# A change to a kernel

A Trainium2 kernel in raw Bass. Each change is traced through the code before it is run; then its result is given, and at the end why.

## The inputs

From the reference program:

~~~python
kernel_name = 'mk_dlrm_tower_d1_rec_r8_1ddd2b'
~~~

The reference program's inputs, by name, type and shape:

~~~text
dense_ctx: float32 [512, 16]
ids: int32 [512, 39]
tbl_0: float32 [1000, 16]
tbl_1: float32 [1250, 16]
tbl_2: float32 [1250, 16]
tbl_3: float32 [12500, 16]
tbl_4: float32 [125000, 16]
tbl_5: float32 [12500, 16]
tbl_6: float32 [1250, 16]
tbl_7: float32 [125000, 16]
tbl_8: float32 [1250, 16]
tbl_9: float32 [12500, 16]
tbl_10: float32 [1000, 16]
tbl_11: float32 [12500, 16]
tbl_12: float32 [1250, 16]
tbl_13: float32 [12500, 16]
tbl_14: float32 [1250, 16]
tbl_15: float32 [12500, 16]
tbl_16: float32 [125000, 16]
tbl_17: float32 [12500, 16]
tbl_18: float32 [125000, 16]
tbl_19: float32 [12500, 16]
tbl_20: float32 [125000, 16]
tbl_21: float32 [1000, 16]
tbl_22: float32 [12500, 16]
tbl_23: float32 [12500, 16]
tbl_24: float32 [1250, 16]
tbl_25: float32 [1000, 16]
tbl_26: float32 [125000, 16]
tbl_27: float32 [1250, 16]
tbl_28: float32 [125000, 16]
tbl_29: float32 [12500, 16]
tbl_30: float32 [1000, 16]
tbl_31: float32 [1250, 16]
tbl_32: float32 [1000, 16]
tbl_33: float32 [1250, 16]
tbl_34: float32 [125000, 16]
tbl_35: float32 [1000, 16]
tbl_36: float32 [1000, 16]
tbl_37: float32 [1250, 16]
tbl_38: float32 [1250, 16]
W_top1: float32 [400, 512]
b_top1: float32 [512]
W_top2: float32 [512, 256]
b_top2: float32 [256]
W_top3: float32 [256, 1]
L0_rec_f0: float32 [1521, 128]
L0_rec_f1: float32 [4992, 128]
L0_rec_f2: float32 [4992, 128]
~~~

## The kernel

This version passes the check below. Lines that stand in the diff are not repeated here, as marked.

~~~python
import concourse.bass as bass
from concourse import mybir
from contextlib import ExitStack
F0, D, MAPS = 39, 16, 128
B, CB, SB = 512, 32, 8
CHUNKS = B // CB
# ... lines 7 to 14 stand in the diff
FG = (F0 + 3) // 4
FG_ROWS = [32 * min(4, F0 - 4 * i) for i in range(FG)]
GG = MAPS // 32
# ... lines 18 to 42 stand in the diff
        def sb(name, shape, dt=fp32):
            return ctx.enter_context(nc.sbuf_tensor(name, shape, dt))
        def bank(name):
            return ctx.enter_context(nc.psum_tensor(name, [128, 512], fp32))
# ... lines 47 to 53 stand in the diff
        w0_sb = sb("w0_sb", [3 * F0, T0, MAPS])
        w1_hi = sb("w1_hi", [128, FG * GG, MAPS], f32r)
        w1_lo = sb("w1_lo", [128, FG * GG, MAPS], f32r)
        w2_sb = sb("w2_sb", [128, F0, MAPS])
        wt1_sb = sb("wt1_sb", [128, 3, H1])
        wt1d_sb = sb("wt1d_sb", [D, H1])
        wt2_sb = sb("wt2_sb", [128, H1 // 128, H2])
        wt3_sb = sb("wt3_sb", [128, H2 // 128])
# ... lines 62 to 73 stand in the diff
        x1_rep = sb("x1_rep", [128, 2, GG, COLS])
        z_sb = sb("z_sb", [128, RING, 2, COLS])
        z_hi = sb("z_hi", [128, RING, 2, COLS], f32r)
        z_lo = sb("z_lo", [128, RING, 2, COLS], f32r)
        x2_sb = sb("x2_sb", [128, COLS])
        x2t_sb = sb("x2t_sb", [128, 2, 128 + F0 + 1])
        diag_sb = sb("diag_sb", [128, 2, SB, F0 + 1])
        s_sb = sb("s_sb", [128, FG * GG, BT])
        out0 = sb("out0", [128, BT])
        out2 = sb("out2", [128, BT])
        h1_sb = sb("h1_sb", [128, H1 // 128, BT])
        h2_sb = sb("h2_sb", [128, H2 // 128, BT])
        y_sb = sb("y_sb", [1, B])
        w0_raw = z_sb[0:3 * F0, :, :, :].rearrange("p r j c -> p (r j c)")
        w0a_raw = w0_raw[:, 0:T0 * MAPS].rearrange("p (t m) -> p t m", t=T0)
        w0b_raw = w0_raw[:, T0 * MAPS:2 * T0 * MAPS].rearrange("p (t m) -> p t m", t=T0)
        rep_ps = [bank("rep_ps0"), bank("rep_ps1")]
        pair_ps = bank("pair_ps")
        x1_ps = bank("x1_ps")
        x2_ps = [bank("x2_ps0"), bank("x2_ps1")]
        turn_ps = bank("turn_ps")
        s_ps = bank("s_ps")
        first_banks = [pair_ps, s_ps, x2_ps[0], x2_ps[1]]
        consts_in = sem("consts_in")
        ids_in = sem("ids_in")
        w0_in = sem("w0_in")
        w1_in = sem("w1_in")
# ... lines 101 to 114 stand in the diff
        z0_ready = sem("z0_ready")
        x1_done = sem("x1_done")
        x1_ready = sem("x1_ready")
        x1_spread = [[sem(f"x1_spread{p}{jp}") for jp in range(2)] for p in range(2)]
        rep_done = sem("rep_done")
        z_ready = sem("z_ready")
        z_hi_ready = sem("z_hi_ready")
        z_lo_pool = sem("z_lo_pool")
        z_lo_dve = sem("z_lo_dve")
        l1_done = sem("l1_done")
        x2_ready = sem("x2_ready")
        sum0_done = sem("sum0_done")
        x2t_done = sem("x2t_done")
        x2t_ready = sem("x2t_ready")
        diag_ready = sem("diag_ready")
        s_done = sem("s_done")
        s_ready = sem("s_ready")
        out2_done = sem("out2_done")
        out2_ready = sem("out2_ready")
        h1_done = sem("h1_done")
        h1_ready = sem("h1_ready")
        h2_done = sem("h2_done")
        h2_ready = sem("h2_ready")
        y_done = sem("y_done")
        y_ready = sem("y_ready")
        y_stored = sem("y_stored")
        def on_pool(n):
            return n % HALVES in POOL_LO[n // HALVES % PER_BT]
        per_tile = {pool_has: sum(on_pool(n) == pool_has for n in range(HALVES * PER_BT)) for pool_has in (True, False)}
        def wait_z_lo(eng, t, n):
            mine = on_pool(n)
            whole = n // (HALVES * PER_BT)
            count = per_tile[mine] * whole + sum(on_pool(i) == mine for i in range(n - whole * HALVES * PER_BT + 1))
            eng.wait_ge(z_lo_pool if mine else z_lo_dve, per_tile[mine] * t + count)
        LATE = 8
        SPREADS = 16 * 2 * 4
        def exists(t, k):
            return not isinstance(t, int) or 0 <= 4 * t + k < CHUNKS
        def slots(eng, one, first=None):
            one(0, -2)
            if first:
                first()
            one(0, -1)
            one(0, 0)
            with eng.Fori(0, B // BT - 1) as t:
                for k in range(1, PER_BT + 1):
                    one(t, k)
            for k in range(1, PER_BT + 1):
                one(B // BT - 1, k)
        block = ctx.enter_context(nc.Block())
        @block.sync
        def _(sp):
            sp.dma_start(sel_sb[:, :], sel.bitcast(bf16)).then_inc(consts_in, 16)
            sp.dma_start(eye_sb[:, :], eye_mask).then_inc(consts_in, 16)
            sp.dma_start(w0a_raw, w0a).then_inc(w0_in, 16)
            sp.dma_start(w0b_raw, w0b).then_inc(w0_in, 16)
            sp.dma_start(s_sb[:, :, :], w1).then_inc(w1_in, 16)
            sp.dma_start(w2_sb[:, :, :], w2).then_inc(late_in, 16)
            sp.dma_start(wt1_sb[:, :, :], wt1).then_inc(late_in, 16)
            sp.dma_start(wt1d_sb[:, :], wt1d).then_inc(late_in, 16)
            sp.dma_start(wt2_sb[:, :, :], wt2).then_inc(late_in, 16)
            sp.dma_start(wt3_sb[:, :], wt3).then_inc(late_in, 16)
            sp.dma_start(bt1_sb[:, :], bt1).then_inc(late_in, 16)
            sp.dma_start(bt2_sb[:, :], bt2).then_inc(late_in, 16)
            sp.dma_start(dense_sb[:, :], dense_t).then_inc(late_in, 16)
            def slot(t, k):
                n = k + 1
                if exists(t, n):
                    sp.wait_ge(x1_ready, 4 * t + n + 1)
                    for j in range(GG):
                        for r in range(4):
                            sp.dma_start(x1_rep[32 * r:32 * r + 32, n % 2, j, :],
                                         x1_sb[32 * j:32 * j + 32, n % 2, :]).then_inc(x1_spread[n % 2][j // 2], 16)
            slots(sp, slot)
            sp.wait_ge(y_ready, B // BT)
            sp.dma_start(y, y_sb[:, :]).then_inc(y_stored, 16)
            sp.wait_ge(y_stored, 16)
# ... lines 192 to 220 stand in the diff
                        nc.gpsimd.tensor_tensor(
                            diag_sb[:, s % 2, :, :],
                            x2t_sb[:, s % 2, 128:].rearrange("p (a f) -> p a f", a=1).broadcast_to([128, SB, F0 + 1]),
                            mask.rearrange("p (b a) -> p b a", a=1).broadcast_to([128, SB, F0 + 1]),
                            ALU.mult).then_inc(diag_ready, 1)
                    n = HALVES * k + h + AHEAD_POOL
                    if exists(t, k + (h + AHEAD_POOL) // HALVES) and on_pool(n):
                        pool.wait_ge(z_hi_ready, HALVES * 4 * t + n + 1)
                        if not isinstance(t, int) or HALVES * 4 * t + n >= RING:
                            pool.wait_ge(l1_done, HALVES * 4 * t + n + 1 - RING)
# ... lines 231 to 241 stand in the diff
            act.wait_ge(w1_in, 16)
            nc.scalar.activation(w1_hi[:, :, :], s_sb[:, :, :], ACT.Copy).then_inc(w1_hi_ready, 1)
            def slot(t, k):
                for h in range(HALVES):
                    if h == 0 and exists(t, k - 1):
                        act.wait_ge(l1_done, HALVES * 4 * t + HALVES * k)
                        nc.scalar.activation(x2_sb[:, :], x2_ps[(k - 1) % 2][:, :], ACT.Copy).then_inc(x2_ready, 1)
                    if h in TURNED_AT and exists(t, k - 1):
                        s = TURNED_AT.index(h)
                        act.wait_ge(x2t_done, SUBS * 4 * t + SUBS * (k - 1) + s + 1)
                        nc.scalar.activation(x2t_sb[:, s % 2, 0:128 + F0], turn_ps[:, 0:128 + F0], ACT.Copy)\
                            .then_inc(x2t_ready, 1)
                    if h in S_COPY_AT and exists(t, k - 1):
                        s = S_COPY_AT.index(h)
                        act.wait_ge(s_done, SUBS * 4 * t + SUBS * (k - 1) + s + 1)
                        at = (k - 1) % PER_BT * CB + s * SB
                        nc.scalar.activation(s_sb[:, 0:F0 + 1, at:at + SB].rearrange("p f b -> p b f"),
                                             s_ps[:, 0:SB * (F0 + 1)].rearrange("p (b f) -> p b f", b=SB),
                                             ACT.Copy).then_inc(s_ready, 1)
                    if h == X1_AT[-1] and exists(t, k + 1):
                        act.wait_ge(x1_done, 4 * t + k + 2)
                        if not isinstance(t, int) or 4 * t + k + 1 >= 2:
                            for jp in range(2):
# ... lines 265 to 276 stand in the diff
                    if k == PER_BT and h == OUT2_AT[-1] + 1:
                        act.wait_ge(out2_done, t + 1)
                        nc.scalar.activation(out2[:, :], s_ps[:, 0:BT], ACT.Copy).then_inc(out2_ready, 1)
                    if k == PER_BT and h == H1_AT + 1:
                        act.wait_ge(late_in, 16 * LATE)
                        act.wait_ge(h1_done, t + 1)
                        for m in range(H1 // 128):
                            last = nc.scalar.activation(h1_sb[:, m, :], turn_ps[:, m * BT:(m + 1) * BT], ACT.Relu,
                                                        bias=bt1_sb[:, m:m + 1])
                        last.then_inc(h1_ready, 1)
                    if k == PER_BT and h == H2_AT + 1:
                        act.wait_ge(h2_done, t + 1)
                        for m in range(H2 // 128):
                            last = nc.scalar.activation(h2_sb[:, m, :], s_ps[:, m * BT:(m + 1) * BT], ACT.Relu,
                                                        bias=bt2_sb[:, m:m + 1])
                        last.then_inc(h2_ready, 1)
                    n = HALVES * k + h + AHEAD_Z
                    if exists(t, k + (h + AHEAD_Z) // HALVES):
                        act.wait_ge(z_ready, HALVES * 4 * t + n + 1)
                        if not isinstance(t, int) or HALVES * 4 * t + n >= RING:
                            act.wait_ge(l1_done, HALVES * 4 * t + n + 1 - RING)
                        nc.scalar.activation(z_hi[:, n % RING, :, :], z_sb[:, n % RING, :, :],
                                             ACT.Copy).then_inc(z_hi_ready, 1)
                if k == PER_BT:
                    act.wait_ge(y_done, t + 1)
                    row = t * BT if isinstance(t, int) else act.snap(t * BT)
                    nc.scalar.activation(y_sb[:, bass.ds(row, BT)], turn_ps[0:1, 0:BT], ACT.Copy).then_inc(y_ready, 1)
            slots(act, slot)
        @block.vector
        def _(dve):
            dve.wait_ge(w0_in, 32)
            nc.vector.tensor_tensor(w0_sb[:, :, :], w0a_raw, w0b_raw, ALU.add).then_inc(w0_ready, 1)
            dve.wait_ge(w1_hi_ready, 1)
# ... lines 310 to 331 stand in the diff
                for h in range(HALVES):
                    if exists(t, k + (h + AHEAD_Z) // HALVES):
                        n = HALVES * k + h + AHEAD_Z
                        i, jp = n % HALVES // 2, n % 2
                        dve.wait_ge(rep_done, FG * 4 * t + n // 2 + 1)
                        if n % HALVES < 2:
                            at = k + 1
                            dve.wait_ge(x1_spread[at % 2][jp], SPREADS * (2 * t) + SPREADS * (at // 2 + 1))
                        if not isinstance(t, int) or HALVES * 4 * t + n >= RING:
                            dve.wait_ge(z_hi_ready, HALVES * 4 * t + n + 1 - RING)
                            wait_z_lo(dve, t, n - RING)
                        nc.vector.tensor_tensor(
                            z_sb[:, n % RING, :, :],
                            rep_ps[n // 2 % 2][:, :].rearrange("p (a c) -> p a c", a=1).broadcast_to([128, 2, COLS]),
                            x1_rep[:, n // HALVES % 2, 2 * jp:2 * jp + 2, :],
                            ALU.mult).then_inc(z_ready, 1)
                    if h in PAIR_AT and k != -1 and exists(t, k + 1):
                        i = PAIR_AT.index(h)
                        rows = T0_ROWS[i]
                        dve.wait_ge(pair_done, T0 * 4 * t + T0 * (k + 1) + i + 1)
                        nc.vector.tensor_tensor(z0_sb[0:rows, :], pair_ps[0:rows, :], a_sb[0:rows, :],
                                                ALU.mult).then_inc(z0_ready, 1)
                    n = HALVES * k + h + AHEAD_DVE
                    if exists(t, k + (h + AHEAD_DVE) // HALVES) and not on_pool(n):
                        dve.wait_ge(z_hi_ready, HALVES * 4 * t + n + 1)
                        if not isinstance(t, int) or HALVES * 4 * t + n >= RING:
                            dve.wait_ge(l1_done, HALVES * 4 * t + n + 1 - RING)
                        nc.vector.tensor_tensor(z_lo[:, n % RING, :, :], z_sb[:, n % RING, :, :],
                                                z_hi[:, n % RING, :, :].bitcast(fp32),
                                                ALU.subtract).then_inc(z_lo_dve, 1)
                    if h == 3 and exists(t, k - 1):
                        at = (k - 1) % PER_BT * CB
                        dve.wait_ge(x1_ready, 4 * t + k)
                        nc.vector.tensor_reduce(
# ... lines 366 to 373 stand in the diff
                for i, rows in enumerate(T0_ROWS):
                    dve.wait_ge(pair_done, i + 1)
                    nc.vector.tensor_tensor(z_sb[0:rows, i // 2, i % 2, :], first_banks[i % 4][0:rows, :],
                                            a_sb[0:rows, :], ALU.mult).then_inc(z0_ready, 1)
            slots(dve, slot, first_pairs)
        @block.tensor
        def _(pe):
            pe.wait_ge(consts_in, 32)
# ... lines 382 to 396 stand in the diff
                        rows = T0_ROWS[q]
                        pe.wait_ge(z0_ready, T0 * 4 * t + T0 * (k + 1) + q + 1)
                        if q == 0:
                            pe.wait_ge(x1_ready, 4 * t + k + 1)
                        mm = nc.tensor.matmul(x1_ps[:, :], w0_sb[0:rows, q, :], z0_sb[0:rows, :],
                                              start=(q == 0), stop=(q == T0 - 1))
                        if q == T0 - 1:
                            mm.then_inc(x1_done, 1)
                    if h in PAIR_AT and k != -1 and exists(t, k + 1):
                        q = PAIR_AT.index(h)
                        rows = T0_ROWS[q]
# ... lines 408 to 440 stand in the diff
                        q = OUT2_AT.index(h)
                        if q == 0:
                            pe.wait_ge(late_in, 16 * LATE)
                            pe.wait_ge(s_ready, SUBS * 4 * t + SUBS * PER_BT)
                        for f in range(F0 * q // len(OUT2_AT), F0 * (q + 1) // len(OUT2_AT)):
                            mm = nc.tensor.matmul(s_ps[:, 0:BT], w2_sb[:, f, :], s_sb[:, f, :],
                                                  start=(f == 0), stop=(f == F0 - 1))
                        if f == F0 - 1:
                            mm.then_inc(out2_done, 1)
                    if k == PER_BT and h == H1_AT:
# ... lines 451 to 457 stand in the diff
                            nc.tensor.matmul(to, wt1_sb[:, 0, cols], out0[:, :], start=True, stop=False)
                            nc.tensor.matmul(to, wt1_sb[:, 1, cols], s_sb[:, F0, :], start=False, stop=False)
                            nc.tensor.matmul(to, wt1_sb[:, 2, cols], out2[:, :], start=False, stop=False)
                            mm = nc.tensor.matmul(to, wt1d_sb[:, cols], dense_sb[:, bass.ds(t * BT, BT)],
                                                  start=False, stop=True)
                        mm.then_inc(h1_done, 1)
                    if k == PER_BT and h == H2_AT:
                        pe.wait_ge(h1_ready, t + 1)
                        for m in range(H2 // 128):
                            for q in range(H1 // 128):
                                mm = nc.tensor.matmul(s_ps[:, m * BT:(m + 1) * BT], wt2_sb[:, q, m * 128:(m + 1) * 128],
                                                      h1_sb[:, q, :], start=(q == 0), stop=(q == H1 // 128 - 1))
                        mm.then_inc(h2_done, 1)
                    if k == PER_BT and h == Y_AT:
                        pe.wait_ge(h2_ready, t + 1)
                        for q in range(H2 // 128):
                            mm = nc.tensor.matmul(turn_ps[0:1, 0:BT], wt3_sb[:, q:q + 1], h2_sb[:, q, :],
                                                  start=(q == 0), stop=(q == H2 // 128 - 1))
                        mm.then_inc(y_done, 1)
                    if exists(t, k):
                        n = HALVES * k + h
                        if n == 0 and isinstance(t, int) and t == 0:
                            pe.wait_ge(w1_lo_ready, 1)
                        wait_z_lo(pe, t, n)
                        rows = FG_ROWS[i]
                        for jj in range(2):
                            w = GG * i + 2 * (h % 2) + jj
                            acc = x2_ps[k % 2][:, :]
                            hi, lo = z_hi[0:rows, n % RING, jj, :], z_lo[0:rows, n % RING, jj, :]
                            nc.tensor.matmul(acc, w1_hi[0:rows, w, :], hi, start=(w == 0), stop=False)
                            nc.tensor.matmul(acc, w1_hi[0:rows, w, :], lo, start=False, stop=False)
                            mm = nc.tensor.matmul(acc, w1_lo[0:rows, w, :], hi, start=False,
                                                  stop=(w == FG * GG - 1))
                        mm.then_inc(l1_done, 1)
                    if h in S_AT and exists(t, k - 1):
                        s = S_AT.index(h)
                        pe.wait_ge(diag_ready, SUBS * 4 * t + SUBS * (k - 1) + s + 1)
                        if s > 0:
                            pe.wait_ge(s_ready, SUBS * 4 * t + SUBS * (k - 1) + s)
                        nc.tensor.matmul(s_ps[:, 0:SB * (F0 + 1)], x2t_sb[:, s % 2, 0:128],
                                         diag_sb[:, s % 2, :, :].rearrange("p b f -> p (b f)"),
                                         start=True, stop=True).then_inc(s_done, 1)
            def first_pairs():
                def select(i):
# ... lines 502 to 508 stand in the diff
                    select(i)
                pe.wait_ge(w0_ready, 1)
                for i, rows in enumerate(T0_ROWS):
                    pe.wait_ge(z0_ready, i + 1)
                    mm = nc.tensor.matmul(x1_ps[:, :], w0_sb[0:rows, i, :], z_sb[0:rows, i // 2, i % 2, :],
                                          start=(i == 0), stop=(i == T0 - 1))
                    if i + 4 < T0:
                        select(i + 4)
                mm.then_inc(x1_done, 1)
            slots(pe, slot, first_pairs)
def constants():
    import numpy as np
    one = 0x3F80
# ... lines 522 to 535 stand in the diff
    eye_mask[np.arange(128), 128 + np.arange(128) % SB] = 1
    return sel, eye_mask
def kernel(dense_ctx, ids, W_top1, b_top1, W_top2, b_top2, W_top3, L0_rec_f0, L0_rec_f1, L0_rec_f2, **tables):
    import numpy as np
    import concourse.bacc as bacc
    from concourse.bass_utils import run_bass_kernel_spmd
    sel, eye_mask = constants()
    f = np.arange(F0)
    def pair_rows(w, mirrored):
        out = np.zeros((3 * F0, T0, MAPS), np.float32)
        for s in range(1 if mirrored else 0, SHIFTS):
            g = (f + s) % F0
            out[s % 3 * F0 + f, s // 3] = w[g * F0 + f if mirrored else f * F0 + g]
        return out
# ... lines 550 to 558 stand in the diff
        "w2": f2.reshape(F0, MAPS, MAPS).transpose(1, 0, 2),
        "wt1": np.asarray(W_top1)[0:3 * MAPS].reshape(3, MAPS, H1).transpose(1, 0, 2),
        "wt1d": np.asarray(W_top1)[3 * MAPS:],
        "wt2": np.asarray(W_top2).reshape(H1 // 128, 128, H2).transpose(1, 0, 2),
        "wt3": np.asarray(W_top3).reshape(H2 // 128, 128).T,
        "bt1": np.asarray(b_top1).reshape(H1 // 128, 128).T,
        "bt2": np.asarray(b_top2).reshape(H2 // 128, 128).T,
# ... lines 566 to 578 stand in the diff
    return r.results[0]["out_y"].reshape(B, 1)
~~~

## The check

Each version is built for the chip and then run in the instruction-level simulator with its race detector on. The run must end, and the outputs must be finite and agree with the reference within bounds. A version can fail by a data race, a semaphore race, a deadlock, NaN or inf, wrong values, a read of memory that it has not written, or a refusal by the build. The simulator fills memory that was never written with NaN and refuses most reads of bytes that still belong to an earlier tile.

## Change 1, to the kernel above

~~~diff
--- before.py
+++ after.py
@@ -7,8 +7,9 @@
 COLS = CB * D
 SUBS = CB // SB
 BT, PER_BT = 128, 128 // CB
+PAIR, PAIRS = 2 * CB, B // (2 * CB)
 PARTS = 3
-XR = PARTS * F0
+FH, XH = (F0 + 1) // 2, 64
 SHIFTS = (F0 + 1) // 2
 T0 = (SHIFTS + 2) // 3
 T0_ROWS = [min(3, SHIFTS - 3 * t) * F0 for t in range(T0)]
@@ -18,25 +19,23 @@
 HALVES = 2 * FG
 RING = 4
 H1, H2 = 512, 256
-POOL_LO = [(0, 1, 3, 4, 6, 7, 9, 11, 12, 14, 15, 16, 18, 19), (3, 5, 8, 11, 13, 15, 18),
-           (1, 3, 6, 8, 10, 12, 14, 16, 18), (0, 2, 3, 5, 6, 8, 9, 11, 12, 14, 15, 17, 18)]
-GATHER_PARTS = 32
+POOL_LO = [(0, 1, 3, 4, 6, 7, 9, 10, 12, 13, 15, 16, 18, 19), (1, 3, 5, 8, 10, 12, 14, 16, 18),
+           (0, 1, 3, 4, 6, 7, 9, 10, 12, 13, 15, 16, 18, 19), (1, 3, 5, 8, 10, 12, 14, 16, 18)]
+GATHER_STEPS = 24
 AHEAD_Z, AHEAD_POOL, AHEAD_DVE = 3, 2, 1
 PAIR_AT = (0, 1, 3, 4, 5, 7, 8)
 X1_AT = (1, 3, 4, 5, 7, 8, 9)
 TURN_AT, TURNED_AT, S_AT, S_COPY_AT = ([base + 2 * s for s in range(SUBS)] for base in (1, 2, 3, 4))
 OUT2_AT, H1_AT, H2_AT, Y_AT = (11, 12, 13), 15, 17, 19
-def x0_turn_at(k):
-    return 17 if k % PER_BT == 2 else 12
-def split_at(step):
-    return 12 + step
+SPLIT_AT = (5, 6, 7, 8)
+X0_TURN_AT = (10, 12)
 SEL_A = 0
 SEL_B = SEL_A + 3 * F0
 SEL_F = SEL_B + T0 * 3 * F0
 SEL_3 = SEL_F + FG * 128
 IDB = SEL_3 + F0 + 1
 SEL_COLS = IDB + 128
-def dlrm_tower(nc, dense_t, ids, tables, w0a, w0b, w1, w2, wt1, wt1d, wt2, wt3, bt1, bt2, sel, eye_mask, y):
+def dlrm_tower(nc, dense_t, ids, first_rows, tables, w0a, w0b, w1, w2, wt1, wt1d, wt2, wt3, bt1, bt2, sel, eye_mask, y):
     fp32, bf16, f32r, i32 = mybir.dt.float32, mybir.dt.bfloat16, mybir.dt.float32r, mybir.dt.int32
     ALU, ACT, AX = mybir.AluOpType, mybir.ActivationFunctionType, mybir.AxisListType
     with ExitStack() as ctx:
@@ -47,7 +46,7 @@
         def sem(name):
             return ctx.enter_context(nc.semaphore(name))
         sel_sb = sb("sel_sb", [128, SEL_COLS], bf16)
-        sel_a = sel_sb[0:XR, SEL_A:SEL_A + 3 * F0]
+        sel_a = sel_sb[:, SEL_A:SEL_A + 3 * F0]
         eye_sb = sb("eye_sb", [128, 128 + SB])
         eye = eye_sb[:, 0:128]
         mask = eye_sb[:, 128:128 + SB]
@@ -62,12 +61,13 @@
         bt1_sb = sb("bt1_sb", [128, H1 // 128])
         bt2_sb = sb("bt2_sb", [128, H2 // 128])
         dense_sb = sb("dense_sb", [D, B])
-        ids_sb = sb("ids_sb", [128, B // BT, F0], i32)
-        ids_now = sb("ids_now", [128, F0], i32)
-        e_sb = sb("e_sb", [128, F0, D])
-        e_rest = sb("e_rest", [128, D, F0])
-        e_parts = sb("e_parts", [128, D, PARTS, F0], bf16)
-        x0t = sb("x0t", [XR, 4, COLS], bf16)
+        ids_sb = sb("ids_sb", [128, PAIRS, FH], i32)
+        first_rows_sb = sb("first_rows_sb", [128, 1, FH], i32)
+        ids_now = sb("ids_now", [128, 1, FH], i32)
+        e_sb = sb("e_sb", [128, FH, D])
+        e_rest = sb("e_rest", [128, D, FH])
+        e_parts = sb("e_parts", [128, D, XH], bf16)
+        x0t = sb("x0t", [128, 4, COLS], bf16)
         a_sb = sb("a_sb", [3 * F0, COLS])
         z0_sb = sb("z0_sb", [3 * F0, COLS])
         x1_sb = sb("x1_sb", [128, 2, COLS])
@@ -101,14 +101,14 @@
         late_in = sem("late_in")
         ids_moved = sem("ids_moved")
         e_in = sem("e_in")
+        e_step = sem("e_step")
         e_split = sem("e_split")
-        e_step = sem("e_step")
+        turned = sem("turned")
+        x0t_ready = sem("x0t_ready")
         w0_ready = sem("w0_ready")
         w1_hi_ready = sem("w1_hi_ready")
         w1_lo_ready = sem("w1_lo_ready")
-        ones_ready = sem("ones_ready")
-        turned = sem("turned")
-        x0t_ready = sem("x0t_ready")
+        pads_ready = sem("pads_ready")
         a_done = sem("a_done")
         a_ready = sem("a_ready")
         pair_done = sem("pair_done")
@@ -192,29 +192,33 @@
         @block.gpsimd
         def _(pool):
             pool.dma_start(ids_sb[:, :, :], ids).then_inc(ids_in, 16)
-            pool.wait_ge(ids_in, 16)
-            def gather(t, part):
-                if part == 0:
-                    if not isinstance(t, int) or t > 0:
-                        pool.wait_ge(e_in, 16 * F0 * t)
-                        pool.wait_ge(e_split, t)
-                    nc.gpsimd.tensor_copy(ids_now[:, :], ids_sb[:, bass.ds(t, 1), :].rearrange("p a f -> p (a f)"))\
-                        .then_inc(ids_moved, 1)
+            pool.dma_start(first_rows_sb[:, :, :], first_rows).then_inc(ids_in, 16)
+            nc.gpsimd.memset(e_sb[:, FH - 1, :], 0.0).then_inc(pads_ready, 1)
+            nc.gpsimd.memset(e_parts[:, :, PARTS * FH:], 0.0).then_inc(pads_ready, 1)
+            for half in range(2):
+                nc.gpsimd.memset(x2t_sb[:, half, 128 + F0:], 1.0).then_inc(pads_ready, 1)
+            pool.wait_ge(ids_in, 32)
+            def gather(pair, step):
+                if step == 0:
+                    if not isinstance(pair, int) or pair > 0:
+                        pool.wait_ge(e_split, pair)
+                    nc.gpsimd.tensor_tensor(ids_now[:, :, :], ids_sb[:, bass.ds(pair, 1), :],
+                                            first_rows_sb[:, :, :], ALU.add).then_inc(ids_moved, 1)
                     return
-                for f in range(F0 * (part - 1) // (GATHER_PARTS - 1), F0 * part // (GATHER_PARTS - 1)):
+                for i in range(FH * (step - 1) // (GATHER_STEPS - 1), FH * step // (GATHER_STEPS - 1)):
+                    rows = 128 if FH + i < F0 else XH
                     pool.indirect_dma_start(
-                        out=e_sb[:, f, :], out_offset=None, in_=tables[f],
-                        in_offset=bass.IndirectOffsetOnAxis(ap=ids_now[:, f:f + 1], axis=0)).then_inc(e_in, 16)
+                        out=e_sb[0:rows, i, :], out_offset=None, in_=tables,
+                        in_offset=bass.IndirectOffsetOnAxis(ap=ids_now[0:rows, 0, i:i + 1], axis=0)).then_inc(e_in, 16)
             gather(0, 0)
-            for half in range(2):
-                nc.gpsimd.memset(x2t_sb[:, half, 128 + F0:], 1.0).then_inc(ones_ready, 1)
+            pool.wait_ge(pads_ready, 4)
             pool.wait_ge(ids_moved, 1)
-            for part in range(1, GATHER_PARTS):
-                gather(0, part)
+            for step in range(1, GATHER_STEPS):
+                gather(0, step)
             def slot(t, k):
                 for h in range(HALVES):
-                    if k == 1 and h == 1 and exists(t, PER_BT):
-                        pool.wait_ge(ids_moved, t + 2)
+                    if k % 2 == 1 and h == 1 and exists(t, k + 3):
+                        pool.wait_ge(ids_moved, 2 * t + (k + 3) // 2 + 1)
                     if h in S_AT and exists(t, k - 1):
                         s = S_AT.index(h)
                         pool.wait_ge(x2t_ready, SUBS * 4 * t + SUBS * (k - 1) + s + 1)
@@ -231,11 +235,10 @@
                         nc.gpsimd.tensor_tensor(z_lo[:, n % RING, :, :], z_sb[:, n % RING, :, :],
                                                 z_hi[:, n % RING, :, :].bitcast(fp32),
                                                 ALU.subtract).then_inc(z_lo_pool, 1)
-                    if k == 1 and exists(t, PER_BT):
-                        gather(t + 1, h)
-                    if k == 2 and h < GATHER_PARTS - HALVES and exists(t, PER_BT):
-                        gather(t + 1, HALVES + h)
-            pool.wait_ge(ones_ready, 2)
+                    if k % 2 == 1 and exists(t, k + 3):
+                        gather(2 * t + (k + 3) // 2, h)
+                    if k % 2 == 0 and k > -2 and h < GATHER_STEPS - HALVES and exists(t, k + 2):
+                        gather(2 * t + (k + 2) // 2, HALVES + h)
             slots(pool, slot)
         @block.scalar
         def _(act):
@@ -265,12 +268,16 @@
                                 act.wait_ge(x1_spread[(k + 1) % 2][jp], SPREADS * (2 * t) + SPREADS * ((k + 1) // 2))
                             act.wait_ge(sum0_done, 4 * t + k)
                         nc.scalar.activation(x1_sb[:, (k + 1) % 2, :], x1_ps[:, :], ACT.Copy).then_inc(x1_ready, 1)
-                    if h == x0_turn_at(k) + 1 and exists(t, k + 2):
-                        act.wait_ge(turned, 4 * t + k + 3)
-                        nc.scalar.activation(
-                            x0t[:, (k + 2) % 4, :].rearrange("p (s d b) -> p d s b", s=SUBS, d=D),
-                            turn_ps[0:XR, :].rearrange("p (d s b) -> p d s b", d=D, s=SUBS),
-                            ACT.Copy).then_inc(x0t_ready, 1)
+                    if k % 2 == 0 and h - 1 in X0_TURN_AT and exists(t, k + 2):
+                        part = X0_TURN_AT.index(h - 1)
+                        act.wait_ge(turned, 4 * t + k + 2 + part + 1)
+                        for q in range(2):
+                            last = nc.scalar.activation(
+                                x0t[:, (k + 2 + q) % 4, :].rearrange("p (s d b) -> p d s b", s=SUBS, d=D)
+                                [:, D // 2 * part:D // 2 * (part + 1), :, :],
+                                turn_ps[:, :].rearrange("p (d q s b) -> p d q s b", d=D // 2, q=2, s=SUBS)
+                                [:, :, q, :, :], ACT.Copy)
+                        last.then_inc(x0t_ready, 1)
                     if h == 19 and exists(t, k + 2):
                         act.wait_ge(a_done, 4 * t + k + 3)
                         nc.scalar.activation(a_sb[:, :], pair_ps[0:3 * F0, :], ACT.Copy).then_inc(a_ready, 1)
@@ -310,22 +317,24 @@
             nc.vector.tensor_tensor(w1_lo[:, :, :], s_sb[:, :, :], w1_hi[:, :, :].bitcast(fp32),
                                     ALU.subtract).then_inc(w1_lo_ready, 1)
             e_df = e_sb[:, :, :].rearrange("p f d -> p d f")
-            def split(t, step):
+            def split(pair, step):
+                def part(i):
+                    return e_parts[:, :, FH * i:FH * (i + 1)]
                 if step == 0:
-                    dve.wait_ge(e_in, 16 * F0 * t + 16 * F0)
-                    if not isinstance(t, int) or t > 0:
-                        dve.wait_ge(turned, 4 * t)
-                    nc.vector.tensor_copy(e_parts[:, :, 0, :], e_df).then_inc(e_step, 1)
-                    dve.wait_ge(e_step, 3 * t + 1)
+                    dve.wait_ge(e_in, 16 * FH * pair + 16 * FH)
+                    if not isinstance(pair, int) or pair > 0:
+                        dve.wait_ge(turned, 2 * pair)
+                    nc.vector.tensor_copy(part(0), e_df).then_inc(e_step, 1)
+                    dve.wait_ge(e_step, 3 * pair + 1)
                 if step == 1:
-                    nc.vector.tensor_tensor(e_rest[:, :, :], e_df, e_parts[:, :, 0, :], ALU.subtract).then_inc(e_step, 1)
-                    dve.wait_ge(e_step, 3 * t + 2)
+                    nc.vector.tensor_tensor(e_rest[:, :, :], e_df, part(0), ALU.subtract).then_inc(e_step, 1)
+                    dve.wait_ge(e_step, 3 * pair + 2)
                 if step == 2:
-                    nc.vector.tensor_copy(e_parts[:, :, 1, :], e_rest[:, :, :]).then_inc(e_step, 1)
-                    dve.wait_ge(e_step, 3 * t + 3)
+                    nc.vector.tensor_copy(part(1), e_rest[:, :, :]).then_inc(e_step, 1)
+                    dve.wait_ge(e_step, 3 * pair + 3)
                 if step == 3:
-                    nc.vector.tensor_tensor(e_parts[:, :, 2, :], e_rest[:, :, :], e_parts[:, :, 1, :],
-                                            ALU.subtract).then_inc(e_split, 1)
+                    nc.vector.tensor_tensor(part(2), e_rest[:, :, :], part(1), ALU.subtract).then_inc(e_split, 1)
+            dve.wait_ge(pads_ready, 4)
             for step in range(4):
                 split(0, step)
             def slot(t, k):
@@ -366,8 +375,8 @@
                             out0[:, at:at + CB].rearrange("p (s b) -> p s b", s=SUBS),
                             x1_sb[:, (k - 1) % 2, :].rearrange("p (s d b) -> p s b d", s=SUBS, d=D),
                             axis=AX.X, op=ALU.add).then_inc(sum0_done, 1)
-                    if k == 2 and exists(t, PER_BT) and split_at(0) <= h <= split_at(3):
-                        split(t + 1, h - split_at(0))
+                    if k % 2 == 0 and k > -2 and h in SPLIT_AT and exists(t, k + 2):
+                        split(2 * t + (k + 2) // 2, SPLIT_AT.index(h))
             def first_pairs():
                 dve.wait_ge(w0_ready, 1)
                 dve.wait_ge(a_ready, 1)
@@ -382,15 +391,22 @@
             def slot(t, k):
                 for h in range(HALVES):
                     i = h // 2
+                    turns_x0 = k % 2 == 0 and h in X0_TURN_AT and exists(t, k + 2)
+                    if turns_x0 and h == X0_TURN_AT[0]:
+                        pe.wait_ge(e_split, 2 * t + (k + 2) // 2 + 1)
+                        if exists(t, k - 1):
+                            pe.wait_ge(x2t_ready, SUBS * 4 * t + SUBS * k)
+                    if turns_x0 and h == X0_TURN_AT[1]:
+                        pe.wait_ge(x0t_ready, 4 * t + k + 3)
                     if h % 2 == 0 and exists(t, k + (i + 2) // FG):
                         g = FG * k + i + 2
                         at = (k + (i + 2) // FG) % 4
                         f = (i + 2) % FG
                         if g % FG == 0:
-                            pe.wait_ge(x0t_ready, 4 * t + k + 2)
+                            pe.wait_ge(x0t_ready, 4 * t + 2 * ((k + 1) // 2 + 1))
                         if not isinstance(t, int) or FG * 4 * t + g >= 2:
                             pe.wait_ge(z_ready, HALVES * 4 * t + 2 * (g - 1))
-                        nc.tensor.matmul(rep_ps[g % 2][:, :], sel_sb[0:XR, SEL_F + 128 * f:SEL_F + 128 * (f + 1)],
+                        nc.tensor.matmul(rep_ps[g % 2][:, :], sel_sb[:, SEL_F + 128 * f:SEL_F + 128 * (f + 1)],
                                          x0t[:, at, :], start=True, stop=True).then_inc(rep_done, 1)
                     if h in X1_AT and k != -1 and exists(t, k + 1):
                         q = X1_AT.index(h)
@@ -408,33 +424,31 @@
                         if q == 0:
                             pe.wait_ge(a_ready, 4 * t + k + 2)
                         nc.tensor.matmul(pair_ps[0:rows, :],
-                                         sel_sb[0:XR, SEL_B + 3 * F0 * q:SEL_B + 3 * F0 * q + rows],
+                                         sel_sb[:, SEL_B + 3 * F0 * q:SEL_B + 3 * F0 * q + rows],
                                          x0t[:, (k + 1) % 4, :], start=True, stop=True).then_inc(pair_done, 1)
                     if h in TURN_AT and exists(t, k - 1):
                         s = TURN_AT.index(h)
                         if s == 0:
                             pe.wait_ge(x2_ready, 4 * t + k)
-                            if exists(t, k + 1):
-                                pe.wait_ge(x0t_ready, 4 * t + k + 2)
+                            pairs = 2 * t + (k + 1) // 2 + 1
+                            pe.wait_ge(x0t_ready, 2 * (pairs if not isinstance(t, int) else min(pairs, PAIRS)))
                         else:
                             pe.wait_ge(x2t_ready, SUBS * 4 * t + SUBS * (k - 1) + s)
                         nc.tensor.transpose(turn_ps[:, 0:128], x2_sb[:, 128 * s:128 * s + 128], eye)
                         nc.tensor.matmul(turn_ps[:, 128:128 + F0], x0t[:, (k - 1) % 4, 128 * s:128 * s + 128],
-                                         sel_sb[0:XR, SEL_3:SEL_3 + F0], start=True, stop=True).then_inc(x2t_done, 1)
-                    if h == x0_turn_at(k) and exists(t, k + 2):
-                        q = (k + 2) % 4
-                        if q == 0:
-                            pe.wait_ge(e_split, t + (k + 2) // 4 + 1)
-                        if exists(t, k - 1):
-                            pe.wait_ge(x2t_ready, SUBS * 4 * t + SUBS * k)
-                        for d in range(D):
-                            mm = nc.tensor.matmul(turn_ps[0:XR, CB * d:CB * (d + 1)],
-                                                  e_parts[CB * q:CB * (q + 1), d, :, :].rearrange("p a f -> p (a f)"),
-                                                  sel_sb[CB * q:CB * (q + 1), IDB + CB * q:IDB + CB * (q + 1)],
-                                                  start=True, stop=True)
+                                         sel_sb[:, SEL_3:SEL_3 + F0], start=True, stop=True).then_inc(x2t_done, 1)
+                    if turns_x0:
+                        part = X0_TURN_AT.index(h)
+                        for d in range(D // 2):
+                            for half in range(2):
+                                rows = slice(XH * half, XH * (half + 1))
+                                mm = nc.tensor.matmul(turn_ps[rows, PAIR * d:PAIR * (d + 1)],
+                                                      e_parts[rows, D // 2 * part + d, :],
+                                                      sel_sb[rows, IDB + XH * half:IDB + XH * half + PAIR],
+                                                      start=True, stop=True)
                         mm.then_inc(turned, 1)
                     if h == 19 and exists(t, k + 2):
-                        pe.wait_ge(x0t_ready, 4 * t + k + 3)
+                        pe.wait_ge(x0t_ready, 4 * t + 2 * ((k + 2) // 2 + 1))
                         nc.tensor.matmul(pair_ps[0:3 * F0, :], sel_a, x0t[:, (k + 2) % 4, :],
                                          start=True, stop=True).then_inc(a_done, 1)
                     if k == PER_BT and h in OUT2_AT:
@@ -451,7 +465,7 @@
                         pe.wait_ge(out2_ready, t + 1)
                         pe.wait_ge(sum0_done, 4 * t + 4)
                         if exists(t, k + 2):
-                            pe.wait_ge(x0t_ready, 4 * t + k + 3)
+                            pe.wait_ge(x0t_ready, 4 * t + k + 4)
                         for m in range(H1 // 128):
                             cols = slice(m * 128, (m + 1) * 128)
                             to = turn_ps[:, m * BT:(m + 1) * BT]
@@ -502,7 +516,7 @@
                     if i >= 4:
                         pe.wait_ge(z0_ready, i - 3)
                     nc.tensor.matmul(first_banks[i % 4][0:T0_ROWS[i], :],
-                                     sel_sb[0:XR, SEL_B + 3 * F0 * i:SEL_B + 3 * F0 * i + T0_ROWS[i]],
+                                     sel_sb[:, SEL_B + 3 * F0 * i:SEL_B + 3 * F0 * i + T0_ROWS[i]],
                                      x0t[:, 0, :], start=True, stop=True).then_inc(pair_done, 1)
                 pe.wait_ge(a_ready, 1)
                 for i in range(4):
@@ -522,14 +536,14 @@
     sel = np.zeros((128, SEL_COLS), np.uint16)
     f = np.arange(F0)
     for part in range(PARTS):
-        rows = part * F0 + f
+        row = f // FH * XH + part * FH + f % FH
         for s in range(3):
-            sel[rows, SEL_A + s * F0 + f] = one
+            sel[row, SEL_A + s * F0 + f] = one
         for s in range(SHIFTS):
-            sel[part * F0 + (f + s) % F0, SEL_B + s * F0 + f] = one
+            sel[row[(f + s) % F0], SEL_B + s * F0 + f] = one
         for field in range(F0):
-            sel[part * F0 + field, SEL_F + 32 * field:SEL_F + 32 * (field + 1)] = one
-        sel[rows, SEL_3 + f] = one
+            sel[row[field], SEL_F + 32 * field:SEL_F + 32 * (field + 1)] = one
+        sel[row, SEL_3 + f] = one
     sel[np.arange(128), IDB + np.arange(128)] = one
     eye_mask = np.zeros((128, 128 + SB), np.float32)
     eye_mask[np.arange(128), np.arange(128)] = 1
@@ -550,9 +564,16 @@
     f0, f1, f2 = (np.asarray(a) for a in (L0_rec_f0, L0_rec_f1, L0_rec_f2))
     padded = np.zeros((4 * FG, MAPS, MAPS), np.float32)
     padded[0:F0] = f1.reshape(F0, MAPS, MAPS)
+    def by_half(a):
+        a = np.concatenate([a, np.zeros((len(a), 2 * FH - F0), np.int32)], axis=1)
+        return a.reshape(-1, PAIR, 2, FH).transpose(2, 1, 0, 3).reshape(2 * PAIR, -1, FH)
+    table_rows = [len(tables[f"tbl_{i}"]) for i in range(F0)]
+    first_rows = np.array([sum(table_rows[:i]) for i in range(F0)], np.int32)
     arrays = {
         "dense_t": np.asarray(dense_ctx).T,
-        "ids_in": np.asarray(ids).reshape(B // BT, BT, F0).transpose(1, 0, 2),
+        "ids_in": by_half(np.asarray(ids)),
+        "first_rows": by_half(np.tile(first_rows, (PAIR, 1))),
+        "tables": np.concatenate([np.asarray(tables[f"tbl_{i}"]) for i in range(F0)]),
         "w0a": pair_rows(f0, False),
         "w0b": pair_rows(f0, True),
         "w1": padded.reshape(FG, 4, GG, 32, MAPS).transpose(1, 3, 0, 2, 4).reshape(128, FG * GG, MAPS),
@@ -566,13 +587,11 @@
         "sel": sel,
         "eye_mask": eye_mask,
     }
-    for i in range(F0):
-        arrays[f"tbl_{i}"] = np.asarray(tables[f"tbl_{i}"])
     arrays = {"in_" + n: np.ascontiguousarray(a) for n, a in arrays.items()}
     nc = bacc.Bacc("TRN2", target_bir_lowering=False, num_devices=1)
     a = {n: nc.dram_tensor(n, x.shape, mybir.dt.from_np(x.dtype), kind="ExternalInput").ap() for n, x in arrays.items()}
     y = nc.dram_tensor("out_y", (1, B), mybir.dt.float32, kind="ExternalOutput").ap()
-    dlrm_tower(nc, a["in_dense_t"], a["in_ids_in"], [a[f"in_tbl_{i}"] for i in range(F0)], a["in_w0a"], a["in_w0b"],
+    dlrm_tower(nc, a["in_dense_t"], a["in_ids_in"], a["in_first_rows"], a["in_tables"], a["in_w0a"], a["in_w0b"],
                a["in_w1"], a["in_w2"], a["in_wt1"], a["in_wt1d"], a["in_wt2"], a["in_wt3"], a["in_bt1"], a["in_bt2"],
                a["in_sel"], a["in_eye_mask"], y)
     r = run_bass_kernel_spmd(nc, [arrays], core_ids=[0])
~~~

### Trace

1. Hunks in order.
- Constants: `PAIR`=64, `PAIRS`=8, `FH`=20, `XH`=64; new `POOL_LO`, `GATHER_STEPS`=24, `SPLIT_AT`, `X0_TURN_AT`=(10,12).
- `sel_a` and the `SEL_B`, `SEL_F` and `SEL_3` operands of `sel_sb` go to 128 rows.
- Buffers: `ids_sb` [128,8,20], `first_rows_sb`, `ids_now`, `e_sb` [128,20,16], `e_parts` [128,16,64], `x0t` [128,4,512].
- `ones_ready` becomes `pads_ready`.
- Pool: memsets, an int32 add, gathers per pair from one table; the `e_in` wait is removed.
- ACT: two copies per part from `turn_ps` into `x0t`.
- DVE: split per pair.
- PE: new waits, new turn matmuls into `turn_ps[rows, ...]`.
- Host: `sel` rows, `by_half`, `first_rows`, concatenated `tables`.

2. Host layout. `by_half` gives partition half*64+b, pair, field i: feature half*20+i of sample pair*64+b. Feature 39 is padding. The add is int32 on all three operands, which the Trainium skill, "GPSIMD Engine Reference", gives as an exact integer add. `pool.wait_ge(ids_in, 32)` covers both DMAs in full.

3. Gather. For i=19, `FH + i < F0` is false, so rows=64, and `e_sb[64:128,19]` keeps the memset zero. `20*step//23` over steps 1..23 covers 0..19, so `e_in` gains 320 per pair, matching `16*FH*pair + 16*FH`. Is the memset ordered before the gather into `e_sb[:,19]`? `pool.wait_ge(pads_ready, 4)` precedes steps 1..23; four increments exist. Does the removed `e_in` wait leave `ids_now` or `e_sb` exposed? `e_split >= pair` follows DVE's wait for `e_in` of the previous pair and its reads of `e_sb`, so it covers both. Pair 1: step 0 at k=-1, h=0; `ids_moved >= 2` at h=1; steps 20..23 at k=0. At t=3, k=3, `exists(3,6)` is false, so pair 7 is the last.

4. Split. `dve.wait_ge(pads_ready, 4)` orders the pad columns 60:64 of `e_parts`. At k=0, pair 1 waits `e_in >= 640` and `turned >= 2`, both parts of pair 0, given at k=-2. PE at h=10 waits `e_split >= 2`, given at h=8. Pool issues the last gather of the pair at h=3 and its waits there depend on ACT's earlier steps; no cycle.

5. Order of `turn_ps` between engines, k=0, t=0 and k=2. Part 0 waits `x2t_ready >= 4k`, the last ACT read of chunk k-1. Part 1 waits `x0t_ready >= 4t+k+3`: at k=-2 that is 1, at k=0 it is 3, the part 0 copy. ACT waits `turned >= k+3+part`, matching. The next transpose at k=1 waits pairs=2, `x0t_ready >= 4`, closed. At k=4, `H1_AT` waits 4t+8, the part 1 copy at h=13. For t=3, k=4 the `min` gives 16, the total. At k=3, t=3: pairs=6+3=9, capped to 8. Does the k=4 part 0 turn clash with the y matmul? It comes earlier; y at h=19 waits `h2_ready`, after ACT's h1 reads. Whether ACT's `y_sb` read precedes the next transpose: `x2_ready` is incremented by ACT after that read, which orders it.

6. Overwrite of `x0t`. At k=2, ACT writes slots 0 and 1 at h=11. Slot 1 (chunk 1) is last read by PE at h=7 of k=2 in the `SEL_3` matmul; `turned` fires at h=10 on a later matmul, and matmuls complete in order. Slot 0 was read at k=1. Slots 2 and 3 are not written. Rep matmuls of chunk k+1 start at h=16: for k=1 the wait is 2*(1+1)=4, pair 1 whole. For k=-1 it is 2. At h=19, k=-1: `2*((1)//2+1)`=2 for chunk 1, pair 0; k=0: 4 for chunk 2. All agree.

7. Values. The matmul with lhsT `e_parts[rows, d, :]` [64,64] and an identity block gives partition half*64+part*20+i, column 64*d+b. `sel` uses `row = f//FH*XH + part*FH + f%FH`, the same map. The view `(d q s b)` is 8*2*4*8=512, and b64 = q*32+s*8+b selects chunk k+2+q. Pad rows are zero times zero in `sel`, all finite. `SHIFTS`=20 is unchanged.

8. `POOL_LO`. `per_tile` is computed from the table and both sides use `on_pool`, so counts follow the new tuples.

9. The new turn matmuls as neighbours on PE. For each d: half 0 reads SBUF partitions 0:64, writes `turn_ps[0:64, 64d:64d+64]`; half 1 reads partitions 64:128, writes `turn_ps[64:128, ...]`. The Trainium skill, "TensorE: Matmul & The Clock Gate", sets the tile row from the operands' start partition, so these are row tiles 0 and 64, column tiles 0 and 64, and such tiles run concurrently. All 16 are issued back to back into one bank with no wait; only the last carries `turned`. The old code used one row tile `CB*q` for all 16 matmuls of a turn, so this alternation is new.

10. Is that permitted? The Trainium skill, "PSUM — Partial Sum Buffer", quotes AWS that different column tiles may share a bank on disjoint partitions, but different row tiles may not access the same bank at once, and software has to synchronise them. The measured error is stated for one bank and quadrant; here the quadrants differ (0-1 against 2-3), which weakens the case, but the quoted rule is per bank and nothing in the printed loop orders half 1 after half 0. One counter-sign: in the old code for q>0 the neighbours in `turn_ps` from row tile 0 were separated by waits on `x2t_ready` and `x0t_ready`, so the passing version never had unsynchronised row tiles in one bank. `start=True` on each clears bits only, and nothing accumulates, so values are not the issue.

11. Operand legality. Start partitions 0 and 64 are allowed, outputs are fp32 in one bank, ACT's patterns have three free dims plus the partition, as before. Space per partition shrinks, with the smaller `e_sb`, `e_rest` and `e_parts`; the sum is skipped.

12. Weighing. Semaphore counts, padding and layout close. The open item is step 10: two row tiles writing `turn_ps` with no wait between them, met at the very first turn (k=-2, h=10) on every schedule. If the rule is applied per bank, the run should stop on a PSUM bank conflict; if it is applied per bank and quadrant, the disjoint partitions let it through and the version should pass. Since the writes differ in column tile and quadrant, and the page records different quadrants of one bank as running clean, the pass is forecast as slightly more likely, the riskiest access being closed by `turn_ps[rows, ...]` with disjoint `rows`.

Verdict before the run: it passes the check (chance of passing: 55 in 100).

### Result

The version passed the check.

## Why change 1 passed

A near version failed with a data race:

~~~text
RaceCondition: Serialization hazard (Pool instruction with Q7 core 0 writing SBUF partitions 64-79 then Pool instruction with Q7 core 4 writing SBUF partitions 64-79): the earlier instruction is Pool instruction #7 and engine Pool is only synchronized with Pool instructions through #4 when the current instruction issues; two Q7 cores both reading, or both writing, the same 16 SBUF partitions at the same time can corrupt data and hang the Pool engine (seen on trn2 hardware). Make the Pool engine wait for the earlier instruction's completion before it issues the current one.
Earlier instruction:
[cut]
~~~

From that version to this one:

~~~diff
--- before.py
+++ after.py
@@ -194,5 +194,5 @@
             pool.dma_start(ids_sb[:, :, :], ids).then_inc(ids_in, 16)
             pool.dma_start(first_rows_sb[:, :, :], first_rows).then_inc(ids_in, 16)
-            nc.gpsimd.memset(e_sb[XH:, FH - 1, :], 0.0).then_inc(pads_ready, 1)
+            nc.gpsimd.memset(e_sb[:, FH - 1, :], 0.0).then_inc(pads_ready, 1)
             nc.gpsimd.memset(e_parts[:, :, PARTS * FH:], 0.0).then_inc(pads_ready, 1)
             for half in range(2):
@@ -212,4 +212,5 @@
                         in_offset=bass.IndirectOffsetOnAxis(ap=ids_now[0:rows, 0, i:i + 1], axis=0)).then_inc(e_in, 16)
             gather(0, 0)
+            pool.wait_ge(pads_ready, 4)
             pool.wait_ge(ids_moved, 1)
             for step in range(1, GATHER_STEPS):
~~~

The tightest place was the new run of Pool memsets before the first gather. The near version zeroed only the upper half, `nc.gpsimd.memset(e_sb[XH:, FH - 1, :], 0.0)`. Q7 cores are counted from the operand's start partition, so with a start of 64 core 0 writes partitions 64-79. The next Pool instruction that starts at partition 0 gives those partitions to core 4. The message reports exactly this: core 0, then core 4, both writing 64-79, with no wait between. Both instructions are cut from the message. The earlier one can only be this memset, the one Pool compute instruction there that starts at partition 64; the later one is likely `nc.gpsimd.memset(e_parts[:, :, PARTS * FH:], 0.0)`. The rule comes from the message: two cores writing the same 16 partitions at once is a hazard on trn2, though the tensors differ here.

This version writes `e_sb[:, FH - 1, :]`, so every memset and the `ids_now` add start at partition 0 and each core keeps its own 16 partitions. The wider memset now overlaps the i=19 gather into `e_sb[0:64, 19, :]`; `pool.wait_ge(pads_ready, 4)` orders the two. Leaving out that wait alone was not run.

The alternating row tiles in `turn_ps` passed the simulator, which settles nothing about the chip.

The trace in hindsight. The verdict in step 12 rested on the `turn_ps` row tiles. The place where the near version broke, the start partition of the Pool memsets, was never examined; step 3 closed only the memset against the gather, with `pool.wait_ge(pads_ready, 4)`.

The semaphore counts of steps 3 to 6 hold. Step 3 cites the wrong slot for its true conclusion: pair 8 would start at t=3, k=1, and it is `exists(3, 4)` being false there that makes pair 7 the last. Step 12 overreaches in "the page records different quadrants of one bank as running clean": those clean runs are pairs of two different engines, not two TensorE writes from different row tiles.

Step 12 chose between a per-bank and a per-quadrant rule by guess. The result settles that doubt for the simulator only: it accepts row tiles 0 and 64 in one bank on disjoint quadrants.

To carry over. When a change adds back-to-back Pool compute instructions, compare their start partitions: a different start can put two Q7 cores on the same 16 partitions, and where both read or both write them, a wait or an explicit drain is needed between the two. If a memset is widened to start at partition 0, check that later DMA writes into the newly covered bytes wait for it.
